# A change to a kernel

A Trainium2 kernel in raw Bass. Each change is traced through the code before it is run; then its result is given, and at the end why.

## The inputs

From the reference program:

~~~python
kernel_name = 'mk_flamingo_gated_d4_seqx_r4_1551c4'
~~~

The reference program's inputs, by name, type and shape:

~~~text
x: float32 [2, 1024, 256]
ctx_1024: float32 [2, 77, 256]
mask_BxS2_bf1: bool [2, 77]
g_xattn: float32 [4]
g_ffn: float32 [4]
L0_xattn_fm_w: float32 [16, 16]
L0_xattn_fm_b: float32 [16]
L0_xattn_fc_w: float32 [256, 512]
L0_xattn_fc_b: float32 [256]
L0_ffn_wg_red: float32 [16, 256]
L0_ffn_wg: float32 [8, 16]
L0_ffn_w1: float32 [8, 256, 1024]
L0_ffn_b1: float32 [8, 1024]
L0_ffn_w2: float32 [8, 1024, 256]
L0_ffn_b2: float32 [8, 256]
L1_xattn_W_lin: float32 [512, 256]
L1_xattn_b_lin: float32 [256]
L1_xattn_W_gate: float32 [512, 256]
L1_xattn_b_gate: float32 [256]
L1_ffn_gate_w: float32 [8, 256]
L1_ffn_w_gate: float32 [8, 256, 352]
L1_ffn_w_up: float32 [8, 256, 352]
L1_ffn_w_down: float32 [8, 352, 256]
L1_ffn_sw_gate: float32 [256, 352]
L1_ffn_sw_up: float32 [256, 352]
L1_ffn_sw_down: float32 [352, 256]
L1_ffn_shared_gate_w: float32 [1, 256]
L2_xattn_WQ: float32 [16, 256, 64]
L2_xattn_WK: float32 [16, 256, 64]
L2_xattn_WV: float32 [16, 256, 64]
L2_xattn_WO: float32 [1024, 256]
L2_ffn_w1: float32 [1024, 256]
L2_ffn_conv_w: float32 [1024, 1, 3]
L2_ffn_conv_b: float32 [1024]
L2_ffn_w2: float32 [256, 1024]
L3_xattn_g_x: float32 [256]
L3_xattn_b_x: float32 [256]
L3_xattn_g_l: float32 [256]
L3_xattn_b_l: float32 [256]
L3_xattn_Wq: float32 [256, 1024]
L3_xattn_Wkv: float32 [256, 2048]
L3_xattn_Wout: float32 [1024, 256]
L3_xattn_g_o: float32 [256]
L3_xattn_b_o: float32 [256]
L3_ffn_cn_w1: float32 [256, 256]
L3_ffn_cn_b1: float32 [256]
L3_ffn_cn_w2: float32 [256, 128]
L3_ffn_cn_b2: float32 [128]
L3_ffn_cn_w3: float32 [128, 64]
L3_ffn_cn_b3: float32 [64]
L3_ffn_cn_w4: float32 [64, 1]
L3_ffn_cn_b4: float32 [1]
L3_ffn_gc_w1: float32 [256, 128]
L3_ffn_gc_b1: float32 [128]
L3_ffn_gc_w2: float32 [128, 64]
L3_ffn_gc_b2: float32 [64]
L3_ffn_gc_w3: float32 [64, 1]
L3_ffn_gc_b3: float32 [1]
L3_ffn_adaptive_range: float32 [1]
~~~

## The kernel

This version passes the check below. Parts that the changes do not touch are left out, as marked.

~~~python
from contextlib import ExitStack
import numpy as np
import concourse.bass as bass
from concourse import mybir
F32 = mybir.dt.float32
BF16 = mybir.dt.bfloat16
U8 = mybir.dt.uint8
U32 = mybir.dt.uint32
ALU = mybir.AluOpType
ACT = mybir.ActivationFunctionType
AX = mybir.AxisListType
P = 128
B, S, D = 2, 1024, 256
T = B * S
NT = T // P
NB = T // 512
KD = D // P
# ... lines 18 to 40 left out
EPS_LN = 1e-5
ALL_STAGES = (0, 1, 2, 3, 4, 5, 6, 7)
def build(nc, A, out, stages=ALL_STAGES):
    ctx = ExitStack()
    with ctx:
        def sb(name, shape, dt=F32):
            return ctx.enter_context(nc.sbuf_tensor(name, shape, dt))
        def sem(name):
            return ctx.enter_context(nc.semaphore(name))
        X = sb("x_res", [P, NT, D])
        XN = sb("xn_tok", [P, NT, D])
        XNT = sb("xn_feat", [P, KD, T])
        CT = sb("ctx_feat", [P, KD, B * C])
        CX = sb("ctx_tok", [C, B, D])
        ident = sb("ident", [P, P])
        identb = sb("identb", [P, P], BF16)
        ones = sb("ones", [P, P])
        gates = sb("gates", [P, 8])
        tg = sb("tg", [P, 8])
        sgn = sb("sgn", [P, 4])
        lnst = sb("lnst", [P, NT, 6])
        lnmv = sb("lnmv", [P, NT, 2])
        lnve = sb("lnve", [P, NT])
        lnsd = sb("lnsd", [P, NT])
        lnrs = sb("lnrs", [P, NT])
        WE = sb("w_even", [P, 9216])
        WO = sb("w_odd", [P, 8192])
        AR = sb("arena", [P, 16384])
        small = sb("small", [P, 640])
# ... lines 70 to 72 left out
        PS = ctx.enter_context(nc.psum_tensor("ps", [P, 8, 512], F32))
        def cut(region, at, *shape, rows=P, dt=F32):
            n = int(np.prod(shape))
            words = n if dt == F32 else n // 2
            v = region[0:rows, at:at + words]
            if dt != F32:
                v = v.bitcast(dt)
            if len(shape) == 2:
                v = v.rearrange("p (a b) -> p a b", a=shape[0])
            if len(shape) == 3:
                v = v.rearrange("p (a b c) -> p a b c", a=shape[0], b=shape[1])
            return v
# ... lines 85 to 180 left out
        s6_z = [cut(AR, 14592 + 512 * i, 2, D) for i in range(2)]
# ... lines 182 to 186 left out
        s6_gb = cut(small, 400, 4, KD)
        s6_cm, s6_nm = cut(small, 420, 2, 2), cut(small, 424, 2, 2)
        s6_sm, s6_rc = cut(small, 428, 2, 4), cut(small, 436, 2, 4)
        psf = PS[:, :, :].rearrange("p a n -> p (a n)")
        s6_sc = [psf[:, 0:KV], psf[:, 5 * 512 - KV:5 * 512]]
        s6_main = [psf[:, 0:S], psf[:, 3 * 512:3 * 512 + S]]
        at2 = PS[:, 2, 0:C]
        s6_both = bass.AP(tensor=at2.tensor, offset=at2.offset, ap=[at2.ap[0], [512 - C, 2], [1, C]])
# ... lines 195 to 211 stand in the diff
        s7_gh1 = cut(small, 520, B)
        s7_gh2 = cut(small, 524, B)
# ... lines 214 to 219 stand in the diff
        const_in = sem("const_in")
        stage_end = sem("stage_end")
        memset_done = sem("memset_done")
# ... lines 223 to 225 left out
        w_in = [sem(f"w{s}_in") for s in range(8)]
        ln_var, ln_std, ln_xn = sem("ln_var"), sem("ln_std"), sem("ln_xn")
        ln_tr, ln_fa, ln_fv = sem("ln_tr"), sem("ln_fa"), sem("ln_fv")
# ... lines 229 to 252 left out
        a6_rb, o6_mm, o6_z, o6_sd = sem("a6_rb"), sem("o6_mm"), sem("o6_z"), sem("o6_sd")
        z6_in, m6_sb, g6_sb, x6_b = sem("z6_in"), sem("m6_sb"), sem("g6_sb"), sem("x6_b")
        q5_n, q5_s, q5_w, q5_b = sem("q5_n"), sem("q5_s"), sem("q5_w"), sem("q5_b")
# ... lines 256 to 261 stand in the diff
        left = {"ps_sel": s1n > 0, "ps_mm": s1n > 0, "pos_sb": s1n > 0, "xs_out": 16 * NT * (s1n > 0), "tx_mm": s1n, "tx_sb": s1n,
                "mu_mm": 8 * s1n, "mu_act": 8 * s1n, "mu_sb": 0, "md_mm": SUB * s1n, "md_sb": SUB * s1n, "yg_in": 16 * NT * (s1n > 0)}
        for nm, v in left.items():
            per[nm, 1] = per[nm, 3] = sem(nm)
            base[nm, 1], base[nm, 3] = 0, int(v)
        for nm, each in (("xs_in", 16), ("ys_out", 16)):
            for i in range(2):
                per[nm, 1, i] = per[nm, 3, i] = sem(f"{nm}{i}")
                base[nm, 1, i], base[nm, 3, i] = 0, each * ((s1n + 1 - i) // 2)
# ... lines 271 to 275 left out
        def meet(eng, s):
            eng.drain().then_inc(stage_end, 1)
            eng.wait_ge(stage_end, 4 * ends[s])
        ln_no = {}
# ... lines 280 to 283 left out
        xn_no, m = {}, 0
# ... lines 285 to 288 left out
        tr_no, n = {}, 0
# ... lines 290 to 294 left out
        up_base = {1: 0, 3: E0 * NB if 1 in stages else 0}
        dn_base = {1: 0, 3: NT if 1 in stages else 0}
        NU = 128
        t6_no, t6_sb, done = {}, {}, {"act": 0, "dve": 0}
        for u in range(NU + 2):
            batch = [(4, u - 2)] if u >= 2 else []
            batch += [(i, u - 1) for i in range(4)] if 1 <= u <= NU else []
            batch += [("r", (u - 2) // 2)] if u % 2 == 0 and u >= 2 else []
            for key in batch:
                eng = "dve" if key[0] in (2, 3) else "act"
# ... lines 305 to 310 stand in the diff
            def ld(dst, src, s):
                sp.dma_start(dst, src).then_inc(s, 16)
            for b in range(4):
                ld(X[:, 4 * b:4 * b + 4, :], A["x"].rearrange("(t p) d -> p t d", p=P)[:, 4 * b:4 * b + 4, :], const_in)
            ld(ident[:, :], A["c_ident"], const_in)
            ld(ones[:, :], A["c_ones"], const_in)
# ... lines 317 to 319 left out
            ld(sgn[:, :], A["c_sgn"], const_in)
            def before(s):
                i = stages.index(s)
                if i >= 2:
                    sp.wait_ge(stage_end, 4 * (i - 1))
            def now(s):
                i = stages.index(s)
                if i >= 1:
                    sp.wait_ge(stage_end, 4 * i)
            def vo_trip(s):
# ... lines 330 to 332 left out
                for u in range(4):
                    b, half = u // 2, u % 2
                    sp.wait_ge(vo_sb, B * H * a + 8 * (u + 1))
                    sp.dma_start(vo_dram[a, b, 8 * half:8 * half + 8].rearrange("h c d -> c h d"),
                                 vt[:, u % 2]).then_inc(vo_out[u], 16)
                for u in range(4):
                    sp.wait_ge(vo_out[u], 16 * (a + 1))
                for b in range(B):
                    flat = vo_dram[a, b].rearrange("h c d -> (h c) d")
                    sp.dma_start(VO[:, b, 0:NF - 1], flat[0:(NF - 1) * P].rearrange("(f p) d -> p f d", p=P)).then_inc(vo_in, 16)
                    sp.dma_start(VO[0:FL, b, NF - 1], flat[(NF - 1) * P:HC]).then_inc(vo_in, 16)
            def expert_tiles(st):
                top = 1 if st == 1 else 2
                n_up = HID0 // P if st == 1 else 3
                def rows(i):
                    if i >= 2:
                        sp.wait_ge(per["tx_mm", st], base["tx_mm", st] + i - 1)
                    ld(mx_x[st][i % 2], xs_dram[st][i * TS:(i + 1) * TS].rearrange("(j p) d -> p j d", p=P), per["xs_in", st, i % 2])
                sp.wait_ge(per["pos_sb", st], base["pos_sb", st] + 1)
                nb = WBUF[st]
                for i in range(SLOTS[st]):
                    q = i % nb
                    if i >= nb:
                        rows(i - nb + 3)
                        up = "mu_act" if st == 1 else "mu_mm"
                        sp.wait_ge(per[up, st], base[up, st] + n_up * (i - nb + 1))
                    elif st == 3 and i == nb - 1:
                        sp.wait_ge(dn_mm, dn_base[3] + NT)
# ... lines 361 to 367 left out
                    if i >= nb:
                        sp.wait_ge(per["md_mm", st], base["md_mm", st] + SUB * (i - nb + 1))
# ... lines 370 to 374 left out
                    if i == 1:
                        sp.wait_ge(per["xs_out", st], base["xs_out", st] + 16 * NT * top)
# ... lines 377 to 382 left out
            for s in stages:
# ... lines 384 to 420 left out
                elif s == 5:
                    ld(s5_w1, A["s5_w1t"].rearrange("(k p) n -> p k n", p=P), w_in[5])
                    ld(s5_w2, A["s5_w2t"].rearrange("(m p) d -> p m d", p=P), w_in[5])
                    ld(s5_cw, A["s5_cw"], w_in[5])
                elif s == 6:
                    ld(s6_gb, A["s6_gb"], w_in[6])
                    ld(s6_mb, A["mask"], w_in[6])
                    ld(s6_gob, A["s6_gob"].partition_broadcast(P), w_in[6])
                    ld(s6_wq, A["s6_wq"].rearrange("(k p) n -> p k n", p=P), w_in[6])
                    ld(s6_wk, A["s6_wk"].rearrange("(k p) n -> p k n", p=P), w_in[6])
                    ld(s6_wv, A["s6_wv"].rearrange("(k p) n -> p k n", p=P), w_in[6])
                    ld(s6_wout, A["s6_wout"].rearrange("(c p) d -> p c d", p=P), w_in[6])
# ... lines 433 to 444 stand in the diff
        def _(pe):
            def mm(o, lhsT, rhs, start=True, stop=True, **kw):
                return pe.matmul(o, lhsT, rhs, start=start, stop=stop, **kw)
            def layer_norm(n, tr):
                for g in range(4):
                    pe.wait_ge(ln_xn, NT * xn_no[n] + 4 * g + 4)
                    for k in range(KD):
                        for j in range(4):
                            last = pe.transpose(PS[:, 2 * g + k, j * P:(j + 1) * P], XN[:, 4 * g + j, k * P:(k + 1) * P], ident[:, :])
                        last.then_inc(ln_tr, 1)
                pe.wait_ge(ln_fa, 4 * (tr + 1))
                pe.wait_ge(ln_fv, 4 * (tr + 1))
            def attention(s, score):
# ... lines 458 to 463 left out
                for t in range(NT + 3):
# ... lines 465 to 479 left out
                    if t >= 3:
# ... lines 481 to 487 left out
                        if s == 4 and u == 4:
                            pe.wait_ge(q5_n, 1)
                            mm(PS[:, 7, D:D + 2], ones[:, :], s5_n[:, 0:2]).then_inc(q5_s, 1)
# ... lines 491 to 494 left out
            def stage0():
# ... lines 496 to 498 left out
                for g in range(NG):
                    for tb in range(NB):
                        if n >= 8:
                            pe.wait_ge(prep_sb, n - 7)
                        mm(PS[:, n % 8, :], s0_bd[:, g % 2], XNT[:, g // 2, tb * 512:(tb + 1) * 512]).then_inc(prep_mm, 1)
# ... lines 504 to 638 left out
            def stage3():
# ... lines 640 to 650 left out
                for i in range(NB + 1):
                    if i < NB:
                        tb = i
# ... lines 654 to 665 left out
                    if i >= 1:
                        tb = i - 1
# ... lines 668 to 707 left out
            def stage5():
                def rows_turn(t):
                    pe.wait_ge(q5_q, t + 1)
                    if t >= 2:
                        pe.wait_ge(q5_t, t - 1)
                    for k in range(KD):
                        last = pe.transpose(PS[:, 6 + t % 2, k * P:(k + 1) * P], XN[:, t, k * P:(k + 1) * P], ident[:, :])
                    last.then_inc(q5_tr, 1)
# ... lines 716 to 732 left out
                for i in range(NT + 3):
                    if i < 8:
                        hidden(8 + i)
                    if i < NT:
# ... lines 737 to 740 left out
                        bank = 0 if i > 8 and i % 2 else 4
# ... lines 742 to 744 left out
                    if 2 <= i < NT + 2:
# ... lines 746 to 749 left out
                        bank = PS[:, 6, :].bitcast(BF16)
# ... lines 751 to 761 left out
            def stage6():
# ... lines 763 to 811 left out
                def p_turn(u, i):
                    pe.wait_ge(a6_p, 2 * u + (1 if i < 2 else 2))
                    bank = bank_free((i, u))
# ... lines 815 to 819 left out
                def ctx_turn(u):
                    bank = bank_free((4, u))
                    pe.transpose(PS[0:C, bank, 0:P], s6_p[u % 2][0][:, S:KV], ident[:, :])
                    pe.transpose(PS[0:C, bank, P:2 * P], s6_p[u % 2][1][:, 0:C], ident[:, :]).then_inc(a6_tr, 1)
                def sums_turn(g):
                    pe.wait_ge(a6_rb, g + 1)
                    bank = bank_free(("r", g))
# ... lines 827 to 854 left out
                for u in range(NU + 5):
# ... lines 856 to 873 left out
                    if 1 <= u <= NU:
                        p_turn(u - 1, 2)
                        p_turn(u - 1, 3)
                    if even:
# ... lines 878 to 880 left out
                        if 2 <= u <= NU:
                            sums_turn((u - 2) // 2)
# ... lines 883 to 935 stand in the diff
                todo[s]()
                meet(pe, s)
        @block.scalar
        def _(act):
            chain = [0]
            def link(ins):
                chain[0] += 1
                ins.then_inc(act_chain, 1)
                act.wait_ge(act_chain, chain[0])
            def layer_norm(n, tr=None, gb=None):
                act.wait_ge(ln_var, n + 1)
                act.activation(lnsd[:, :], lnve[:, :], ACT.Sqrt).then_inc(ln_std, 1)
                if tr is None:
                    return
                for g in range(4):
                    act.wait_ge(ln_tr, 8 * tr + 2 * g + 1)
                    dst = XNT[:, 0, g * 512:(g + 1) * 512]
                    if gb is None:
                        act.activation(dst, PS[:, 2 * g, :], ACT.Copy).then_inc(ln_fa, 1)
                    else:
                        act.activation(dst, PS[:, 2 * g, :], ACT.Identity, bias=gb[:, 3, 0:1], scale=gb[:, 2, 0:1]).then_inc(ln_fa, 1)
            def attention(s, scale):
# ... lines 958 to 962 left out
                for t in range(NT + 2):
                    if t < NT:
                        act.wait_ge(at_sub, t0 + t + 1)
                        act.activation(pr[:, t % 3], pr[:, t % 3], ACT.Exp, scale=scale).then_inc(at_exp, 1)
                    if t >= 2:
# ... lines 968 to 971 left out
                        act.activation(pt[:, u % 2, 0:8 * P], PS[:, 4:6, :].rearrange("p a n -> p (a n)"), ACT.Copy).then_inc(at_pta, 1)
            def stage0():
# ... lines 974 to 976 left out
                for g in range(NG):
                    for tb in range(NB):
                        act.wait_ge(prep_mm, n + 1)
                        act.activation(s0_qf[:, g, tb * 512:(tb + 1) * 512], PS[:, n % 8, :], ACT.Exp, bias=s0_zb).then_inc(prep_sb, 1)
                        n += 1
                for g in range(NG):
                    act.wait_ge(prep_mm, n + 1)
                    act.activation(s0_kf[:, g, :], PS[:, n % 8, 0:B * C], ACT.Exp, bias=s0_zb).then_inc(prep_sb, 1)
                    n += 1
                attention(0, 1.0 / 16.0)
            def stage4():
                layer_norm(ln_no[4], tr_no[4])
                pb = 20 if 0 in stages else 0
                for n in range(16):
                    act.wait_ge(prep_mm, pb + n + 1)
                    act.activation((s4_kt, s4_vt)[n % 2][:, n // 2], PS[:, n % 8, 0:B * C], ACT.Copy).then_inc(prep_sb, 1)
                for u in range(B * H):
                    h, kc = divmod(u, KD)
                    act.wait_ge(prep_mm, pb + 16 + u + 1)
                    act.activation(s4_mk[:, :, kc, h * C:(h + 1) * C], PS[:, u % 4, 0:B * C].rearrange("p (b c) -> p b c", b=B), ACT.Copy).then_inc(prep_sb, 1)
                attention(4, DH ** -0.5)
            def stage1():
                layer_norm(ln_no[1], tr_no[1])
                act.wait_ge(gv_ss, 1)
                act.activation(s1_wgn[:, 1:2], s1_wgn[:, 0:1], ACT.Sqrt).then_inc(gv_n, 1)
                act.wait_ge(gt_mm, 4)
                act.activation(s1_xrt.rearrange("p (a n) -> p a n", a=4), PS[0:16, 0:4, :], ACT.Copy).then_inc(gt_sb, 1)
# ... lines 1004 to 1006 left out
                act.activation(s1_rwt.rearrange("p (a n) -> p a n", a=4), PS[0:E0, 0:4, :], ACT.Copy).then_inc(gt_sb, 1)
# ... lines 1008 to 1053 left out
            def stage5():
# ... lines 1055 to 1058 left out
                def rows_copy(t):
                    act.wait_ge(q5_tr, t + 1)
                    act.activation(XNT[:, :, t * P:(t + 1) * P], PS[:, 6 + t % 2, 0:D].rearrange("p (k n) -> p k n", k=KD), ACT.Copy).then_inc(q5_t, 1)
# ... lines 1062 to 1076 left out
                for i in range(NT + 3):
# ... lines 1078 to 1085 left out
                    if i < NT:
                        act.wait_ge(t5_c, i + 1)
                        bank = 0 if i > 8 and i % 2 else 4
                        ps = PS[:, bank:bank + 2, :].rearrange("p a n -> p (a n)")
                        act.activation(s5_q2f[i % 2], ps, ACT.Identity, bias=s5_mg, scale=s5_c2[:, i:i + 1]).then_inc(t5_f, 1)
                    if 1 <= i <= NT:
# ... lines 1092 to 1095 left out
                        act.activation(s5_q2[u % 2], s5_q2f[u % 2], ACT.Copy, bias=-MAGIC).then_inc(t5_q2, 1)
                    if i < 8:
                        silu(8 + i)
            def stage6():
                act.wait_ge(w_in[6], 16 * 7)
# ... lines 1101 to 1103 left out
                act.wait_ge(ln_var, n0 + 3)
                act.activation(lnsd[0:C, 0:B], lnve[0:C, 0:B], ACT.Sqrt).then_inc(ln_std, 1)
# ... lines 1106 to 1109 left out
                def piece(n, j):
                    act.wait_ge(c6_mm, 8 * n + j + 1)
                    bank = j if n == 0 else 7
# ... lines 1113 to 1130 left out
                for u in range(NU + 5):
                    even = u % 2 == 0
                    n, j = u // 8 + 1, u % 8
                    if 2 <= u < NU + 2:
                        v = u - 2
                        g, c0 = v // 2, (v % 2) * P
                        bank = turned((4, v))
# ... lines 1138 to 1140 left out
                    if 1 <= u <= NU:
                        v = u - 1
                        g, c0 = v // 2, (v % 2) * P
                        for i in range(2):
                            bank = turned((i, v))
                            if g >= 2:
                                act.wait_ge(a6_o, g - 1)
                            act.activation(s6_pt[g % 2][0][:, 4 * i:4 * i + 4, c0:c0 + P], PS[:, bank, :].rearrange("p (a n) -> p a n", a=4), ACT.Copy).then_inc(a6_pta, 1)
# ... lines 1149 to 1154 left out
                    if even:
                        if n < 16:
                            piece(n, j + 1)
                        if 2 <= u <= NU:
                            g = (u - 2) // 2
                            bank = turned(("r", g))
                            act.activation(s6_r[g % 2], PS[:, bank, 0:2 * P], ACT.Copy).then_inc(a6_pta, 1)
                        if u >= 4 and (u // 2 - 2) % 32 >= 28:
                            g = u // 2 - 2
                            t = 8 * (g // 32) + 2 * (g % 4)
# ... lines 1165 to 1199 stand in the diff
            for s in stages:
                todo[s]()
                meet(act, s)
        @block.gpsimd
        def _(pool):
            if 0 in stages:
                pool.memset(s0_kfb, 0.0).then_inc(memset_done, 1)
            pool.memset(zero[:, :], 0.0).then_inc(memset_done, 1)
            pool.wait_ge(memset_done, 2 if 0 in stages else 1)
# ... lines 1209 to 1212 left out
            def expert_tiles(st):
                top = 1 if st == 1 else 2
                pool.wait_ge(per["pos_sb", st], base["pos_sb", st] + 1)
# ... lines 1216 to 1220 left out
                for i in range(SLOTS[st]):
                    pool.wait_ge(per["md_sb", st], base["md_sb", st] + SUB * (i + 1))
                    pool.dma_start(ys_dram[st][i * TS:(i + 1) * TS].rearrange("(j p) d -> p j d", p=P), mx_y[st][i % 2]).then_inc(per["ys_out", st, i % 2], 16)
                pool.wait_ge(per["ys_out", st, 0], base["ys_out", st, 0] + 16 * ((SLOTS[st] + 1) // 2))
                pool.wait_ge(per["ys_out", st, 1], base["ys_out", st, 1] + 16 * (SLOTS[st] // 2))
# ... lines 1226 to 1230 left out
            for s in stages:
                if s in (1, 3):
                    expert_tiles(s)
                if s == 6:
# ... lines 1235 to 1237 left out
                    pool.wait_ge(ln_xn, NT * (xn_no[ln_no[6]] + 1))
                    pool.tensor_tensor(X[:, :, :], X[:, :, :], s6_gob[:, 1].unsqueeze(1).broadcast_to([P, NT, D]), ALU.add).then_inc(x6_b, 1)
                meet(pool, s)
        @block.vector
        def _(dve):
            chain = [0]
            def link(ins):
                chain[0] += 1
                ins.then_inc(dve_chain, 1)
                dve.wait_ge(dve_chain, chain[0])
            def layer_norm(n, tr=None, src=X, gb=None):
                for t in range(NT):
                    last = dve.bn_stats(lnst[:, t, :], src[:, t, :])
                link(last)
                for t in range(NT):
                    last = dve.bn_aggr(lnmv[:, t, :], lnst[:, t, :])
                link(last)
                dve.tensor_scalar(lnve[:, :], lnmv[:, :, 1], EPS_LN, None, ALU.add).then_inc(ln_var, 1)
                dve.wait_ge(ln_std, n + 1)
                link(dve.reciprocal(lnrs[:, :], lnsd[:, :]))
                for t in range(NT):
                    dve.tensor_scalar(XN[:, t, :], src[:, t, :], lnmv[:, t, 0:1], lnrs[:, t:t + 1], ALU.subtract, ALU.mult).then_inc(ln_xn, 1)
                if tr is None:
                    dve.wait_ge(ln_xn, NT * (xn_no[n] + 1))
                    return
                for g in range(4):
                    dve.wait_ge(ln_tr, 8 * tr + 2 * g + 2)
                    dst = XNT[:, 1, g * 512:(g + 1) * 512]
                    if gb is None:
                        dve.tensor_copy(dst, PS[:, 2 * g + 1, :]).then_inc(ln_fv, 1)
                    else:
                        dve.tensor_scalar(dst, PS[:, 2 * g + 1, :], gb[:, 2, 1:2], gb[:, 3, 1:2], ALU.mult, ALU.add).then_inc(ln_fv, 1)
# ... lines 1270 to 1551 left out
            def stage5():
# ... lines 1553 to 1588 left out
                for i in range(NT + 4):
# ... lines 1590 to 1594 left out
                    if i < NT:
                        bank = 0 if i > 8 and i % 2 else 4
# ... lines 1597 to 1600 left out
                        dve.reciprocal(s5_c2[:, i:i + 1], s5_m2[:, i:i + 1]).then_inc(t5_c, 1)
# ... lines 1602 to 1608 left out
            def stage6():
                dve.wait_ge(w_in[6], 16 * 7)
# ... lines 1611 to 1619 left out
                dve.tensor_scalar(lnve[0:C, 0:B], lnmv[0:C, 0:B, 1], EPS_LN, None, ALU.add).then_inc(ln_var, 1)
                link(dve.tensor_copy(s6_mbf, s6_mb))
                link(dve.tensor_scalar(s6_mbf, s6_mbf, -1.0, -NEG, ALU.add, ALU.mult))
                dve.wait_ge(ln_std, n0 + 3)
# ... lines 1624 to 1631 left out
                dve.tensor_scalar(s6_gob, s6_gob, tg[:, 3:4], None, ALU.mult).then_inc(g6_sb, 1)
                def piece(n, j):
                    dve.wait_ge(c6_mm, 8 * n + j + 1)
                    bank = j if n == 0 else 7
# ... lines 1636 to 1644 left out
                def normed(g):
# ... lines 1646 to 1653 left out
                    dve.tensor_scalar(lnve[:, t:t + 2], lnmv[:, t:t + 2, 1], EPS_LN, None, ALU.add)
                    for i in range(2):
                        last = dve.scalar_tensor_tensor(out=s6_z[g % 2][:, i], in0=PS[:, 7, i * D:(i + 1) * D], scalar=lnmv[:, t + i, 0:1],
                                                        in1=s6_gob[:, 0], op0=ALU.subtract, op1=ALU.mult)
                    last.then_inc(o6_z, 1)
                def added(g):
                    t = 8 * (g // 32) + 2 * (g % 4)
                    no = 4 * (g // 32) + g % 32 - 27
                    dve.wait_ge(x6_b, 1)
# ... lines 1663 to 1670 stand in the diff
                    even = u % 2 == 0
                    n, j = u // 8 + 1, u % 8
                    if even and 2 <= u <= NU:
                        g = (u - 2) // 2
                        dve.wait_ge(a6_p, 4 * g + 4)
                        link(dve.reciprocal(s6_rc[:, g % 2], s6_sm[:, g % 2]))
# ... lines 1677 to 1704 left out
                            dve.tensor_copy(s6_pt[g % 2][1][:, 4 * (i - 2):4 * (i - 2) + 4, c0:c0 + P], PS[:, 5 + t % 2, :].rearrange("p (a n) -> p a n", a=4)).then_inc(a6_ptv, 1)
                    if even and u >= 4 and (u // 2 - 2) % 32 >= 28:
                        normed(u // 2 - 2)
# ... lines 1708 to 1741 stand in the diff
            dve.tensor_copy(identb[:, :], ident[:, :])
            dve.tensor_copy(onesb[:, :], ones[:, :])
            for s in stages:
                todo[s]()
                meet(dve, s)
def layouts(i):
    f = {k: np.asarray(v) for k, v in i.items()}
    a = {}
    a["x"] = f["x"].reshape(T, D)
# ... lines 1751 to 1828 left out
~~~

## The check

Each version is built for the chip and then run in the instruction-level simulator with its race detector on. The run must end, and the outputs must be finite and agree with the reference within bounds. A version can fail by a data race, a semaphore race, a deadlock, NaN or inf, wrong values, a read of memory that it has not written, or a refusal by the build. The simulator fills memory that was never written with NaN and refuses most reads of bytes that still belong to an earlier tile.

## Change 1, to the kernel above

~~~diff
--- before.py
+++ after.py
@@ -195,17 +195,18 @@
         s7_w1 = cut(WO, 0, KD, D)
         s7_w2 = cut(WO, 512, KD, P)
         s7_w3 = cut(WO, 768, 64)
-        s7_w4 = cut(WO, 832, 1, rows=64)
-        s7_w4b = cut(WO, 840, P, rows=64)
+        s7_w4 = cut(WO, 832, 1)
+        s7_w4b = cut(WO, 840, P)
         s7_g1 = cut(WO, 1000, KD, P)
         s7_g2 = cut(WO, 1256, 64)
         s7_g3 = cut(WO, 1320, 1, rows=64)
         s7_g3b = cut(WO, 1328, P, rows=64)
         s7_b = cut(WO, 1500, 9)
+        s7_b3 = cut(WO, 1512, 9)
         s7_o = XNT
         s7_h1 = cut(AR, 0, KD, T)
         s7_h2 = cut(AR, 4096, T)
-        s7_h3 = cut(AR, 6144, T, rows=64)
+        s7_h3 = cut(AR, 6144, 2, 512)
         s7_c = cut(AR, 8192, T)
         s7_u = cut(AR, 10240, KD, 512)
         s7_mean = cut(small, 512, KD, B)
@@ -214,6 +215,7 @@
         s7_gf = cut(small, 528, B)
         s7_cb = cut(small, 532, B)
         s7_ar6 = cut(small, 536, 3)
+        s7_nb = cut(small, 320, NT)
         xs_dram = {st: nc.dram_tensor(f"expert_rows_in{st}", [SLOTS[st] * TS, D], F32).ap() for st in (1, 3)}
         ys_dram = {st: nc.dram_tensor(f"expert_rows_out{st}", [SLOTS[st] * TS, D], F32).ap() for st in (1, 3)}
         vo_dram = nc.dram_tensor("vo_rows", [2, B, H, C, D], F32).ap()
@@ -256,6 +258,7 @@
         cn6_x, cn6_tr, cn6_f, a6_pta, a6_ptv = sem("cn6_x"), sem("cn6_tr"), sem("cn6_f"), sem("a6_pta"), sem("a6_ptv")
         m7, gc7_mm, gc7, f7_tr, f7_add = sem("m7"), sem("gc7_mm"), sem("gc7"), sem("f7_tr"), sem("f7_add")
         n7_mm, n7_act, n7_dve = sem("n7_mm"), sem("n7_act"), sem("n7_dve")
+        xb7, nb7 = sem("xb7"), sem("nb7")
         out_done = sem("out_done")
         per, base = {}, {}
         s1n = SLOTS[1] if 1 in stages else 0
@@ -305,6 +308,16 @@
                 done[eng] += 1
                 t6_no[key] = len(t6_no)
                 t6_sb[t6_no[key]] = (eng, done[eng])
+        STEPS = 6
+        def n7(layer, s, i=0):
+            at = 4 + 9 * s
+            if layer == 1:
+                return i if s == 0 else at - 9 + (2, 4, 7, 8)[i]
+            if layer == 2:
+                return at + i
+            if layer == 3:
+                return at + (3 if s < STEPS - 1 else 2)
+            return at + (5 if s < STEPS - 1 else 3) + i
         block = ctx.enter_context(nc.Block())
         @block.sync
         def _(sp):
@@ -433,12 +446,13 @@
                 elif s == 7:
                     for dst, src in ((s7_w1, A["s7_w1"].rearrange("(k p) n -> p k n", p=P)),
                                      (s7_w2, A["s7_w2"].rearrange("(k p) n -> p k n", p=P)),
-                                     (s7_w3, A["s7_w3"]), (s7_w4, A["s7_w4"]),
+                                     (s7_w3, A["s7_w3"]), (s7_w4[0:64], A["s7_w4"]), (s7_w4[64:P], A["s7_w4"]),
+                                     (s7_b3[0:64], A["s7_b"][0:64]), (s7_b3[64:P], A["s7_b"][0:64]),
                                      (s7_g1, A["s7_g1"].rearrange("(k p) n -> p k n", p=P)),
                                      (s7_g2, A["s7_g2"]), (s7_g3, A["s7_g3"]), (s7_b, A["s7_b"])):
                         ld(dst, src, w_in[7])
-            sp.wait_ge(stage_end, 4 * len(stages))
             for b in range(4):
+                sp.wait_ge(f7_add, 2 * b + 2)
                 sp.dma_start(out.rearrange("(t p) d -> p t d", p=P)[:, 4 * b:4 * b + 4, :], X[:, 4 * b:4 * b + 4, :]).then_inc(out_done, 16)
             sp.wait_ge(out_done, 64)
         @block.tensor
@@ -883,53 +897,99 @@
                         if u >= 4 and (u // 2 - 2) % 32 >= 28:
                             project(u // 2 - 2)
             def stage7():
-                layer_norm(ln_no[7], tr_no[7])
-                pe.wait_ge(w_in[7], 16 * 8)
-                pe.wait_ge(m7, 1)
-                for k in range(KD):
-                    last = mm(PS[:, 0, 0:B], s7_g1[:, k], s7_mean[:, k], start=(k == 0), stop=(k == 1))
-                last.then_inc(gc7_mm, 1)
-                pe.wait_ge(gc7, 1)
-                mm(PS[0:64, 1, 0:B], s7_g2, s7_gh1).then_inc(gc7_mm, 1)
-                pe.wait_ge(gc7, 2)
-                mm(PS[:, 2, 0:B], s7_g3b, s7_gh2[0:64]).then_inc(gc7_mm, 1)
-                pe.wait_ge(gc7, 3)
-                n = 0
-                for cyc in range(3):
-                    base = 20 * cyc
-                    for i in range(20):
-                        if n >= 8:
-                            pe.wait_ge(n7_act, n - 7)
-                        o = PS[:, n % 8, :]
-                        if i < 8:
-                            tb, m = divmod(i, 2)
-                            if cyc:
-                                pe.wait_ge(n7_dve, NB * (cyc - 1) + tb + 1)
-                            for k in range(KD):
-                                last = mm(o, s7_w1[:, k, m * P:(m + 1) * P], s7_o[:, k, tb * 512:(tb + 1) * 512], start=(k == 0), stop=(k == 1))
-                        elif i < 12:
-                            tb = i - 8
-                            pe.wait_ge(n7_act, base + 2 * tb + 2)
-                            for k in range(KD):
-                                last = mm(o, s7_w2[:, k], s7_h1[:, k, tb * 512:(tb + 1) * 512], start=(k == 0), stop=(k == 1))
-                        elif i < 16:
-                            tb = i - 12
-                            pe.wait_ge(n7_act, base + 8 + tb + 1)
-                            last = mm(o[0:64], s7_w3, s7_h2[:, tb * 512:(tb + 1) * 512])
-                        else:
-                            tb = i - 16
-                            pe.wait_ge(n7_act, base + 12 + tb + 1)
-                            last = mm(o, s7_w4b, s7_h3[:, tb * 512:(tb + 1) * 512])
-                        last.then_inc(n7_mm, 1)
-                        n += 1
-                pe.wait_ge(n7_act, n)
-                for t in range(NT):
-                    pe.wait_ge(n7_dve, NB * 2 + t // 4 + 1)
-                    if t >= 8:
-                        pe.wait_ge(f7_add, t - 7)
+                tr = tr_no[7]
+                def rows_turn(g):
+                    if g < 2:
+                        pe.wait_ge(ln_xn, NT * xn_no[ln_no[7]] + 4 * g + 4)
+                    else:
+                        pe.wait_ge(xb7, 4 * g - 4)
                     for k in range(KD):
-                        last = pe.transpose(PS[:, t % 8, k * P:(k + 1) * P], s7_o[:, k, t * P:(t + 1) * P], ident[:, :])
+                        for j in range(4):
+                            last = pe.transpose(PS[:, 2 * g + k, j * P:(j + 1) * P], XN[:, 4 * g + j, k * P:(k + 1) * P], ident[:, :])
+                        last.then_inc(ln_tr, 1)
+                def bank(n):
+                    if n >= 6:
+                        pe.wait_ge(n7_act, n - 5)
+                    return n % 6
+                def layer1(s, i):
+                    tb, m = 2 * (s % 2) + i // 2, i % 2
+                    o = PS[:, bank(n7(1, s, i)), :]
+                    if s < 2:
+                        pe.wait_ge(ln_fa, 4 * tr + tb + 1)
+                        pe.wait_ge(ln_fv, 4 * tr + tb + 1)
+                    else:
+                        pe.wait_ge(n7_dve, 2 * (s - 2) + i // 2 + 1)
+                    for k in range(KD):
+                        last = mm(o, s7_w1[:, k, m * P:(m + 1) * P], s7_o[:, k, tb * 512:(tb + 1) * 512], start=(k == 0), stop=(k == 1))
+                    last.then_inc(n7_mm, 1)
+                def layer2(s, j):
+                    tb = 2 * (s % 2) + j
+                    o = PS[:, bank(n7(2, s, j)), :]
+                    pe.wait_ge(n7_act, n7(1, s, 2 * j + 1) + 1)
+                    for k in range(KD):
+                        last = mm(o, s7_w2[:, k], s7_h1[:, k, tb * 512:(tb + 1) * 512], start=(k == 0), stop=(k == 1))
+                    last.then_inc(n7_mm, 1)
+                def layer3(s):
+                    q = bank(n7(3, s))
+                    pe.wait_ge(n7_act, n7(2, s, 1) + 1)
+                    for j in range(2):
+                        tb = 2 * (s % 2) + j
+                        last = mm(PS[64 * j:64 * j + 64, q, :], s7_w3, s7_h2[:, tb * 512:(tb + 1) * 512])
+                    last.then_inc(n7_mm, 1)
+                def layer4(s):
+                    q = [bank(n7(4, s, j)) for j in range(2)]
+                    pe.wait_ge(n7_act, n7(3, s) + 1)
+                    for j in range(2):
+                        mm(PS[:, q[j], :], s7_w4b[64 * j:64 * j + 64], s7_h3[64 * j:64 * j + 64, s % 2]).then_inc(n7_mm, 1)
+                def back(p):
+                    pe.wait_ge(n7_dve, 8 + p // 2 + 1)
+                    if p >= 2:
+                        pe.wait_ge(f7_add, p - 1)
+                    for i in range(2):
+                        for k in range(KD):
+                            last = pe.transpose(PS[:, 6 + p % 2, i * D + k * P:i * D + (k + 1) * P], s7_o[:, k, (2 * p + i) * P:(2 * p + i + 1) * P], ident[:, :])
                     last.then_inc(f7_tr, 1)
+                for g in range(3):
+                    rows_turn(g)
+                pe.wait_ge(w_in[7], 16 * 11)
+                layer1(0, 0)
+                layer1(0, 1)
+                rows_turn(3)
+                layer1(0, 2)
+                layer1(0, 3)
+                for s in range(STEPS):
+                    more = s + 1 < STEPS
+                    layer2(s, 0)
+                    layer2(s, 1)
+                    if s == 0:
+                        pe.wait_ge(m7, 1)
+                        for k in range(KD):
+                            last = mm(PS[:, 7, 0:B], s7_g1[:, k], s7_mean[:, k], start=(k == 0), stop=(k == 1))
+                        last.then_inc(gc7_mm, 1)
+                    if more:
+                        layer1(s + 1, 0)
+                    else:
+                        back(0)
+                        back(1)
+                    layer3(s)
+                    if s == 0:
+                        pe.wait_ge(gc7, 1)
+                        mm(PS[0:64, 7, 8:8 + B], s7_g2, s7_gh1).then_inc(gc7_mm, 1)
+                    if more:
+                        layer1(s + 1, 1)
+                    else:
+                        back(2)
+                    if s == 0:
+                        pe.wait_ge(gc7, 2)
+                        mm(PS[:, 7, 16:16 + B], s7_g3b, s7_gh2[0:64]).then_inc(gc7_mm, 1)
+                    layer4(s)
+                    if more:
+                        layer1(s + 1, 2)
+                        layer1(s + 1, 3)
+                    else:
+                        back(3)
+                for p in range(4, 8):
+                    back(p)
             todo = {0: stage0, 1: stage1, 2: stage2, 3: stage3, 4: stage4, 5: stage5, 6: stage6, 7: stage7}
             pe.wait_ge(const_in, 16 * 10)
             for s in stages:
@@ -1165,35 +1225,65 @@
                             act.wait_ge(o6_z, 4 * (g // 32) + g % 32 - 27)
                             act.activation(lnsd[:, t:t + 2], lnve[:, t:t + 2], ACT.Sqrt).then_inc(o6_sd, 1)
             def stage7():
-                layer_norm(ln_no[7], tr_no[7])
-                act.wait_ge(w_in[7], 16 * 8)
-                act.wait_ge(gc7_mm, 1)
-                act.activation(s7_gh1, PS[:, 0, 0:B], ACT.Gelu, bias=s7_b[:, 4:5]).then_inc(gc7, 1)
-                act.wait_ge(gc7_mm, 2)
-                act.activation(s7_gh2[0:64], PS[0:64, 1, 0:B], ACT.Gelu, bias=s7_b[0:64, 5:6]).then_inc(gc7, 1)
-                act.wait_ge(gc7_mm, 3)
-                act.activation(s7_gf, PS[:, 2, 0:B], ACT.Sigmoid, bias=s7_b[:, 7:8]).then_inc(gc7, 1)
-                n = 0
-                for cyc in range(3):
-                    for i in range(20):
-                        act.wait_ge(n7_mm, n + 1)
-                        o = PS[:, n % 8, :]
-                        if i < 8:
-                            tb, m = divmod(i, 2)
-                            last = act.activation(s7_h1[:, m, tb * 512:(tb + 1) * 512], o, ACT.Gelu, bias=s7_b[:, m:m + 1])
-                        elif i < 12:
-                            tb = i - 8
-                            last = act.activation(s7_h2[:, tb * 512:(tb + 1) * 512], o, ACT.Gelu, bias=s7_b[:, 2:3])
-                        elif i < 16:
-                            tb = i - 12
-                            last = act.activation(s7_h3[:, tb * 512:(tb + 1) * 512], o[0:64], ACT.Gelu, bias=s7_b[0:64, 3:4])
-                        else:
-                            tb = i - 16
-                            if cyc:
-                                act.wait_ge(n7_dve, NB * (cyc - 1) + tb + 1)
-                            last = act.activation(s7_c[:, tb * 512:(tb + 1) * 512], o, ACT.Sigmoid, bias=s7_b[:, 6:7])
-                        last.then_inc(n7_act, 1)
-                        n += 1
+                n = ln_no[7]
+                act.wait_ge(ln_var, n + 1)
+                act.activation(lnsd[:, :], lnve[:, :], ACT.Sqrt).then_inc(ln_std, 1)
+                act.wait_ge(nb7, 1)
+                def rows_norm(t):
+                    act.activation(XN[:, t, :], X[:, t, :], ACT.Identity, bias=s7_nb[:, t:t + 1], scale=lnrs[:, t:t + 1]).then_inc(xb7, 1)
+                def rows_copy(g):
+                    act.wait_ge(ln_tr, 8 * tr_no[7] + 2 * g + 1)
+                    act.activation(XNT[:, 0, g * 512:(g + 1) * 512], PS[:, 2 * g, :], ACT.Copy).then_inc(ln_fa, 1)
+                for t in range(8, 12):
+                    rows_norm(t)
+                rows_copy(0)
+                for t in range(12, 14):
+                    rows_norm(t)
+                rows_copy(1)
+                for t in range(14, 16):
+                    rows_norm(t)
+                act.wait_ge(w_in[7], 16 * 11)
+                def layer1(s, i):
+                    tb, m = 2 * (s % 2) + i // 2, i % 2
+                    j = n7(1, s, i)
+                    act.wait_ge(n7_mm, j + 1)
+                    act.activation(s7_h1[:, m, tb * 512:(tb + 1) * 512], PS[:, j % 6, :], ACT.Gelu, bias=s7_b[:, m:m + 1]).then_inc(n7_act, 1)
+                rows_copy(2)
+                layer1(0, 0)
+                layer1(0, 1)
+                rows_copy(3)
+                layer1(0, 2)
+                layer1(0, 3)
+                for s in range(STEPS):
+                    more = s + 1 < STEPS
+                    for j in range(2):
+                        tb = 2 * (s % 2) + j
+                        act.wait_ge(n7_mm, n7(2, s, j) + 1)
+                        act.activation(s7_h2[:, tb * 512:(tb + 1) * 512], PS[:, n7(2, s, j) % 6, :], ACT.Gelu, bias=s7_b[:, 2:3]).then_inc(n7_act, 1)
+                    if s == 0:
+                        act.wait_ge(gc7_mm, 1)
+                        act.activation(s7_gh1, PS[:, 7, 0:B], ACT.Gelu, bias=s7_b[:, 4:5]).then_inc(gc7, 1)
+                    if more:
+                        layer1(s + 1, 0)
+                    act.wait_ge(n7_mm, n7(3, s) + 1)
+                    act.activation(s7_h3[:, s % 2], PS[:, n7(3, s) % 6, :], ACT.Gelu, bias=s7_b3[:, 3:4]).then_inc(n7_act, 1)
+                    if s == 0:
+                        act.wait_ge(gc7_mm, 2)
+                        act.activation(s7_gh2[0:64], PS[0:64, 7, 8:8 + B], ACT.Gelu, bias=s7_b[0:64, 5:6]).then_inc(gc7, 1)
+                    if more:
+                        layer1(s + 1, 1)
+                    if s == 0:
+                        act.wait_ge(gc7_mm, 3)
+                        act.activation(s7_gf, PS[:, 7, 16:16 + B], ACT.Sigmoid, bias=s7_b[:, 7:8]).then_inc(gc7, 1)
+                    for j in range(2):
+                        tb = 2 * (s % 2) + j
+                        act.wait_ge(n7_mm, n7(4, s, j) + 1)
+                        if s >= 2:
+                            act.wait_ge(n7_dve, 2 * (s - 2) + j + 1)
+                        act.activation(s7_c[:, tb * 512:(tb + 1) * 512], PS[:, n7(4, s, j) % 6, :], ACT.Sigmoid, bias=s7_b[:, 6:7]).then_inc(n7_act, 1)
+                    if more:
+                        layer1(s + 1, 2)
+                        layer1(s + 1, 3)
             todo = {0: stage0, 1: stage1, 2: stage2, 3: stage3, 4: stage4, 5: stage5, 6: stage6, 7: stage7}
             act.wait_ge(const_in, 16 * 10)
             act.activation(tg[:, :], gates[:, :], ACT.Tanh).then_inc(tanh_done, 1)
@@ -1663,8 +1753,13 @@
                     dve.wait_ge(o6_sd, no)
                     link(dve.reciprocal(lnrs[:, t:t + 2], lnsd[:, t:t + 2]))
                     for i in range(2):
-                        dve.scalar_tensor_tensor(out=X[:, t + i, :], in0=s6_z[g % 2][:, i], scalar=lnrs[:, t + i:t + i + 1], in1=X[:, t + i, :],
-                                                 op0=ALU.mult, op1=ALU.add)
+                        last = dve.scalar_tensor_tensor(out=X[:, t + i, :], in0=s6_z[g % 2][:, i], scalar=lnrs[:, t + i:t + i + 1], in1=X[:, t + i, :],
+                                                        op0=ALU.mult, op1=ALU.add)
+                    link(last)
+                    for i in range(2):
+                        last = dve.bn_stats(lnst[:, t + i, :], X[:, t + i, :])
+                    if g == NU // 2 - 1:
+                        link(last)
                 for j in range(0, 8, 2):
                     piece(0, j)
                 for u in range(NU + 6):
@@ -1708,34 +1803,54 @@
                     if not even and u >= 5 and ((u - 1) // 2 - 2) % 32 >= 28:
                         added((u - 1) // 2 - 2)
             def stage7():
-                layer_norm(ln_no[7], tr_no[7])
-                dve.wait_ge(ln_fa, 4 * (tr_no[7] + 1))
-                dve.wait_ge(ln_fv, 4 * (tr_no[7] + 1))
-                dve.wait_ge(w_in[7], 16 * 8)
+                n, tr = ln_no[7], tr_no[7]
+                for t in range(NT):
+                    last = dve.bn_aggr(lnmv[:, t, :], lnst[:, t, :])
+                link(last)
+                dve.tensor_scalar(lnve[:, :], lnmv[:, :, 1], EPS_LN, None, ALU.add).then_inc(ln_var, 1)
+                dve.wait_ge(ln_std, n + 1)
+                link(dve.reciprocal(lnrs[:, :], lnsd[:, :]))
+                dve.scalar_tensor_tensor(out=s7_nb, in0=lnmv[:, :, 0], scalar=-1.0, in1=lnrs[:, :], op0=ALU.mult, op1=ALU.mult).then_inc(nb7, 1)
+                for t in range(8):
+                    dve.tensor_scalar(XN[:, t, :], X[:, t, :], lnmv[:, t, 0:1], lnrs[:, t:t + 1], ALU.subtract, ALU.mult).then_inc(ln_xn, 1)
+                for g in range(4):
+                    dve.wait_ge(ln_tr, 8 * tr + 2 * g + 2)
+                    dve.tensor_copy(XNT[:, 1, g * 512:(g + 1) * 512], PS[:, 2 * g + 1, :]).then_inc(ln_fv, 1)
+                dve.wait_ge(ln_fa, 4 * (tr + 1))
+                dve.wait_ge(ln_fv, 4 * (tr + 1))
+                dve.wait_ge(w_in[7], 16 * 11)
                 link(dve.tensor_reduce(s7_mean, XNT[:, :, :].rearrange("p k (b n) -> p k b n", b=B), AX.X, ALU.add))
                 dve.tensor_scalar(s7_g3b, ones[0:64, :], s7_g3, None, ALU.mult)
-                dve.tensor_scalar(s7_w4b, ones[0:64, :], s7_w4, None, ALU.mult)
+                dve.tensor_scalar(s7_w4b, ones[:, :], s7_w4, None, ALU.mult)
                 dve.tensor_scalar(s7_mean, s7_mean, 1.0 / S, None, ALU.mult).then_inc(m7, 1)
                 dve.tensor_scalar(s7_ar6[:, 0:1], s7_b[:, 8:9], 0.6, None, ALU.mult)
                 dve.tensor_scalar(s7_ar6[:, 1:2], s7_b[:, 8:9], 1.4, None, ALU.mult)
                 link(dve.tensor_scalar(s7_ar6[:, 2:3], s7_b[:, 8:9], -1.0, 0.1, ALU.mult, ALU.add))
                 dve.wait_ge(gc7, 3)
                 link(dve.tensor_scalar(s7_cb, s7_gf, s7_ar6[:, 1:2], s7_ar6[:, 2:3], ALU.mult, ALU.add))
-                for cyc in range(3):
-                    for tb in range(NB):
-                        dve.wait_ge(n7_act, 20 * cyc + 16 + tb + 1)
-                        if cyc == 0:
-                            pass
-                        cc = s7_c[:, tb * 512:(tb + 1) * 512]
-                        o = s7_o[:, :, tb * 512:(tb + 1) * 512]
-                        link(dve.tensor_scalar(cc, cc, s7_ar6[:, 0:1], s7_cb[:, tb // 2:tb // 2 + 1], ALU.mult, ALU.add))
-                        dve.tensor_tensor(s7_u[:, 0], cc, o[:, 1], ALU.mult)
-                        link(dve.tensor_tensor(s7_u[:, 1], cc, o[:, 0], ALU.mult))
-                        dve.scalar_tensor_tensor(out=o[:, 0], in0=s7_u[:, 0], scalar=sgn[:, 1:2], in1=o[:, 0], op0=ALU.mult, op1=ALU.add)
-                        dve.scalar_tensor_tensor(out=o[:, 1], in0=s7_u[:, 1], scalar=sgn[:, 2:3], in1=o[:, 1], op0=ALU.mult, op1=ALU.add).then_inc(n7_dve, 1)
-                for t in range(NT):
-                    dve.wait_ge(f7_tr, t + 1)
-                    dve.scalar_tensor_tensor(out=X[:, t, :], in0=PS[:, t % 8, 0:D], scalar=tg[:, 7:8], in1=X[:, t, :], op0=ALU.mult, op1=ALU.add).then_inc(f7_add, 1)
+                def twist(s, j):
+                    tb = 2 * (s % 2) + j
+                    dve.wait_ge(n7_act, n7(4, s, j) + 1)
+                    cc = s7_c[:, tb * 512:(tb + 1) * 512]
+                    o = s7_o[:, :, tb * 512:(tb + 1) * 512]
+                    link(dve.tensor_scalar(cc, cc, s7_ar6[:, 0:1], s7_cb[:, tb // 2:tb // 2 + 1], ALU.mult, ALU.add))
+                    dve.tensor_tensor(s7_u[:, 0], cc, o[:, 1], ALU.mult)
+                    link(dve.tensor_tensor(s7_u[:, 1], cc, o[:, 0], ALU.mult))
+                    dve.scalar_tensor_tensor(out=o[:, 0], in0=s7_u[:, 0], scalar=sgn[:, 1:2], in1=o[:, 0], op0=ALU.mult, op1=ALU.add)
+                    dve.scalar_tensor_tensor(out=o[:, 1], in0=s7_u[:, 1], scalar=sgn[:, 2:3], in1=o[:, 1], op0=ALU.mult, op1=ALU.add).then_inc(n7_dve, 1)
+                def added(p):
+                    dve.wait_ge(f7_tr, p + 1)
+                    x = X[:, 2 * p:2 * p + 2, :].rearrange("p a b -> p (a b)")
+                    dve.scalar_tensor_tensor(out=x, in0=PS[:, 6 + p % 2, :], scalar=tg[:, 7:8], in1=x, op0=ALU.mult, op1=ALU.add).then_inc(f7_add, 1)
+                for s in range(STEPS - 1):
+                    twist(s, 0)
+                    twist(s, 1)
+                for p in range(4):
+                    added(p)
+                twist(STEPS - 1, 0)
+                twist(STEPS - 1, 1)
+                for p in range(4, 8):
+                    added(p)
             todo = {0: stage0, 1: stage1, 2: stage2, 3: stage3, 4: stage4, 5: stage5, 6: stage6, 7: stage7}
             dve.wait_ge(const_in, 16 * 10)
             dve.wait_ge(tanh_done, 1)
~~~

### Trace

1. Hunks in order.
 - Layouts: `s7_w4` and `s7_w4b` grow to 128 rows, `s7_b3` is new at WO 1512, `s7_h3` becomes `[P, 2, 512]` at AR 6144, and `s7_nb` is new at small 320.
 - Semaphores `xb7` and `nb7`, the numbering `n7`, and `STEPS = 6`.
 - Sync: three more weight loads; the output now waits on `f7_add`.
 - PE stage 7: row transposes in banks 0-7, layers in banks 0-5, gate matmuls in bank 7, back transposes in banks 6 and 7.
 - ACT stage 7: normalises rows 8-15, copies, runs the layers in a new order.
 - DVE stage 6: `added` gains a link and `bn_stats`. DVE stage 7: aggregate, `s7_nb`, rows 0-7, four copies, `twist`, paired `added`.

2. Weights. The list has w1, w2, w3, two w4, two b3, g1, g2, g3 and b, which is 11 loads. All three compute engines wait for `16 * 11`. `s7_b3` covers words 1512-1520, past `s7_b` at 1500-1508, and both halves are loaded. `s7_w4b` (840-967) has all 128 rows written from `ones[:, :]` and a 128-row `s7_w4`. The counts agree.

3. Numbering. Step 0: layer 1 is 0-3, layer 2 is 4 and 5, `layer1(1,0)` is 13-9+2=6, layer 3 is 7, `layer1(1,1)` is 8, layer 4 is 9 and 10, `layer1(1,2)` and `layer1(1,3)` are 11 and 12. Step 1 begins at 13. Step 5 has at=49: 49, 50, 51, then 52 and 53. PE issues in this order and ACT consumes in it, so `n7_mm` and `n7_act` match the indices.

4. Stage 6 statistics. `link(last)` closes the two X updates before `bn_stats` reads them. Groups 28-31 and 60-63 give t = 0, 2, ..., 14, so all 16 tiles get statistics. g=63 comes at u=131, inside `range(NU + 6)`, and is linked; `meet` drains as well. Stage 7 then aggregates written bytes.

5. Norm split. `s7_nb` is -mean*rs, both inputs linked, and it increments `nb7`, which ACT awaits. ACT computes rs*x - mean*rs for rows 8-15. PE group 0 waits for `ln_xn` at base+4 and group 1 at base+8; groups 2 and 3 wait for `xb7` at 4 and 8. DVE makes exactly eight `ln_xn` increments. These counts close.

6. Do the first layer units reuse banks safely? Transposes of group g fill banks 2g and 2g+1; ACT copies 2g (`ln_fa`), DVE copies 2g+1 (`ln_fv`).
 - Units 0 and 1, banks 0 and 1: s=0, tb=0, waits `ln_fa` and `ln_fv` at 4tr+1. Both copies of group 0 are done.
 - Units 2 and 3, banks 2 and 3: tb=1, waits at 4tr+2. Group 1 is done.
 - Unit 4, bank 4: `layer2(0,0)` waits `n7_act >= 2`. ACT runs `rows_copy(2)` before `layer1(0, 0)`, so the bank 4 read is complete.
 - Unit 5, bank 5: `layer2(0,1)`. `bank(5)` makes no wait because `if n >= 6` is false. The only wait is `n7_act >= 4`.

7. Question: what orders DVE's read of bank 5 before unit 5's write? That read is `dve.tensor_copy(XNT[:, 1, g * 512:(g + 1) * 512], PS[:, 2 * g + 1, :])` with g=2, bringing `ln_fv` to 4tr+3. PE has so far waited for `ln_fv` only at 4tr+2. An indirect path through ACT would need ACT to learn of the third DVE copy. ACT's waits up to unit 3 are `ln_var`, `nb7`, `ln_tr`, `w_in[7]` and `n7_mm`; none comes from a DVE instruction after the `s7_nb` one. `xb7` is ACT's own. `ln_tr` at 6 only lets the DVE copy start. `layer1(1,0)`, which does wait for 4tr+3, and `m7` both come after unit 5 on PE. The removed `layer_norm` had `ln_fv >= 4 * (tr + 1)`, which covered this bank. The bank 5 read and write are unordered, on overlapping bytes.

8. Severity. The Trainium skill's PSUM page says different engines on one bank and quadrant at the same time collide, and asks for semaphore guards by bank. Four Gelu passes make the copy likely to finish earlier in time, so values would probably be right, but no semaphore establishes it.

9. Bank 7. The gate matmul waits for `m7`, which follows DVE's waits for all four `ln_fa` and `ln_fv`. Columns 0, 8 and 16 are read in turn through `gc7`. That reuse is covered. Bank 6 is first reused by `back(0)`, much later.

10. Packed halves. `layer3` writes partitions 0-63 and 64-127 of one bank, different quadrants, so the start clears do not meet. `layer4` uses row tiles 0 and 64 but in two banks q[0] and q[1], which avoids the row-tile collision of that page. Operand partitions match at 64.

11. Buffer reuse. `s7_h3[:, s % 2]` is rewritten at s+2, after `n7_mm` has passed `layer4(s)`. `s7_c` at s>=2 waits `n7_dve >= 2*(s-2)+j+1`: s=2, j=0 needs 1; s=5, j=1 needs 8. `layer1(2,0)` needs `n7_dve` 1 and `layer1(5,3)` needs 8. All are produced before they are needed.

12. Deadlock and tail. `back(0)` and `back(1)` need `n7_dve` 9, `back(2)` and `back(3)` need 10, from `twist(4,*)`, which needs layer 4 of step 4 only. `added(0)` lets `back(2)` go. DVE finishes `added(3)` after `back(3)`, then `twist(5,*)` brings 11 and 12 for pairs 4-7. No cycle appears. Output block b waits for 2b+2 pair updates, exactly its four tiles.

13. Weighing. Arithmetic, counts and tail hold. The one opening is bank 5 between DVE's group 2 copy and PE's unit 5, absent from the semaphore graph on every schedule. A detector that judges by ordering should report it as a data race; only one judging by actual overlap in time would let it by.

Verdict before the run: it fails with a data race (chance of passing: 12 in 100).

### Result

The version failed with a data race.

~~~text
PsumBankConflict: PSUM bank conflict (core 0): PE WRITE(ps) and the earlier DVE READ(ps) both use PSUM bank 5, partitions 0-31, and nothing orders them: the earlier instruction is DVE instruction #2816 and engine PE is only synchronized with DVE instructions through #2815.
Prior Instruction I-22982 : DVE TensorCopy wait:S[ln_tr]>=54 out=[dt.float32@xn_feat_set+3072:[[4096, 128], [1, 512]]] in=[dt.float32@ps_set+2560:[[4096, 128], [1, 512]]]  update:S[ln_fv]++1
Current Instruction I-13193 :  PE Matmult wait:S[n7_act]>=4 out=[dt.float32@ps_set+2560:[[4096, 128], [1, 512]]] in=[dt.float32@arena_set+512:[[16384, 128], [1, 512]], dt.float32@w_odd_set+512:[[8192, 128], [1, 128]]] start_tensor_calc=True stop_tensor_calc=False tile_size=(128, 128) tile_position=(0, 0) 
~~~

## Trying a fix

Step 7 found this: DVE #2816 is the group 2 copy (`ln_tr` 54 = 8*6+6), reading bank 5; PE's unit 5 waits only `n7_act` 4 and knows DVE through #2815. `layer2(0, 1)` must wait for that copy's `ln_fv`, 4*6+3 = 27, directly.

~~~diff
--- before.py
+++ after.py
@@ -927,4 +927,6 @@
                     o = PS[:, bank(n7(2, s, j)), :]
                     pe.wait_ge(n7_act, n7(1, s, 2 * j + 1) + 1)
+                    if s == 0 and j == 1:
+                        pe.wait_ge(ln_fv, 4 * tr + 3)
                     for k in range(KD):
                         last = mm(o, s7_w2[:, k], s7_h1[:, k, tb * 512:(tb + 1) * 512], start=(k == 0), stop=(k == 1))
~~~

The third `ln_fv` increment comes from the bank 5 read itself, so unit 5 can start only after it. It needs `rows_turn(2)`, which PE has issued by then, so no cycle arises. Bank 4 is ordered through ACT, banks 0 to 3 by `layer1`, bank 7 by `m7` and bank 6 by `n7_dve`. What remains is a second fault hidden behind this one, perhaps in the words at `small` 320 or in stage 6 lines left out. Chance of passing: 86 in 100.

The patched version passed the check.

The run confirms that one `ln_fv` wait before `layer2(0, 1)` cures the fault; the patched version was not run on a chip. PE gives up only the chance to issue unit 5 before that copy ends, and `layer1(1, 0)` already waits for the same count. The cause's "must wait for that copy's `ln_fv`, 4*6+3 = 27, directly" is too strong: an ACT wait for it before its `layer1(0, 3)` would pass the order on through `n7_act`.

## Why change 1 failed

The deciding rule comes from the message and from the Trainium skill's PSUM page: accesses of two engines to one bank and quadrant must be ordered by semaphores, directly or through another engine. Before the change, PE's `layer_norm` ended with waits for all four `ln_fa` and all four `ln_fv` copies, ahead of every layer matmul. By that page an overlap in time raises `PSUM_COLLISION` and can spoil the read.

The trace in hindsight. The verdict before the run was right. Step 7 decided it, and step 6 correctly closed bank 4, since ACT's `rows_copy(2)` precedes `layer1(0, 0)`.

The result settles step 13's doubt whether the detector judges by ordering. Steps 11 and 12 agree with the pass of the patched version, which changes only a wait in `layer2`. Step 8's remark that the copy probably finishes first remains a guess that no run shows.

To carry over. When a blanket wait on all PSUM evacuations is split into per-group waits, take each bank's first new writer and check it against the last access of every other engine to that bank, including banks reached by a later layer whose own waits concern only its operands.
